# A change to a kernel

A Trainium2 kernel in Tile for eight cores. Each change is traced through the code before it is run; then its result is given, and at the end why.

## The inputs

From the reference program:

~~~python
kernel_name = 'mk_xattn_ffn_d1_seqx_r4_ccf8cf'
~~~

The reference program's inputs, by name, type and shape, before any split over the cores:

~~~text
x: bfloat16 [4, 512, 512]
ctx_1024: bfloat16 [4, 512, 256]
L0_xattn_in_proj_w: bfloat16 [512, 256]
L0_xattn_conv_w: bfloat16 [512, 4]
L0_xattn_conv_b: bfloat16 [512]
L0_xattn_x_proj_w: bfloat16 [48, 512]
L0_xattn_dt_proj_w: bfloat16 [512, 16]
L0_xattn_dt_proj_b: bfloat16 [512]
L0_xattn_A_log: bfloat16 [512, 16]
L0_xattn_D: bfloat16 [512]
L0_ffn_w_gate: bfloat16 [2048, 512]
L0_ffn_w_up: bfloat16 [2048, 512]
L0_ffn_w_down: bfloat16 [512, 2048]
~~~

## The kernel

This version passes the check below. Parts that the changes do not touch are left out, as marked.

~~~python
import concourse.bass as bass
from concourse import mybir
F32 = mybir.dt.float32
BF = mybir.dt.bfloat16
AF = mybir.ActivationFunctionType
ALU = mybir.AluOpType
PSUM = bass.MemoryType.PSUM
P = 128
L = 512
NS = 16
CH = 128
NCH = L // CH
SEG = CH + 2
HN = 8
CHUNKS = [(c * 128, 128) for c in range(4)]
NK = len(CHUNKS)
LAST = NK - 1
TOK = 64
# ... lines 19 to 31 stand in the diff
HC_ENG = {(1, 1): 'DVE', (15, 1): 'DVE', (4, 1): 'DVE', (2, 0): 'DVE', (14, 0): 'DVE', (6, 1): 'DVE', (11, 0): 'DVE', (0, 0): 'DVE', (10, 1): 'DVE', (12, 1): 'DVE', (9, 0): 'DVE'}
SPLIT = (0, 1, 2, 5, 8, 9, 11, 13, 14, 15)
BM_POOL = {8: -25, 5: 5, 2: 0, 6: -40, 1: 5, 14: 5}
GT_ENG = {3: 'DVE', 2: 'DVE'}
NPASS = [2, 2, 2, 4]
SILU = (2, 3)
FPRIO = [80, -380, 150, 210]
HEAD = [-180, -60, 120, -640]
class Task:
    def __init__(self, eng, dur, fn, deps, prio, lat, dma, ring, tmin, nolat, seq):
        self.eng, self.dur, self.fn, self.deps, self.prio = eng, dur, fn, deps, prio
        self.lat, self.dma, self.ring, self.tmin, self.nolat, self.seq = lat, dma, ring, tmin, nolat, seq
        self.start = self.done = None
class Ring:
# ... lines 46 to 49 left out
    def ready(self):
# ... lines 51 to 53 left out
        if any(r.start is None for r in readers):
            return None
        return max(r.done for r in readers)
class Sched:
    def __init__(self, filler=None):
        self.left, self.n, self.filler, self.cols = [], 0, filler, {}
    def pe_time(self, at, cols, count=True):
        while cols > 0:
            k = int((at + T0) // TICK)
            busy = self.cols.get(k - 1, 0) >= 3060
            rate = 1 / 0.833 if not busy else 1.95 if self.cols.get(k - 2, 0) >= 3060 else 2.4
            room = (k + 1) * TICK - T0 - at
# ... lines 66 to 68 left out
            at += n / rate
            cols -= n
        return int(at) + 1
    def fill(self, at):
        if self.filler is None or at < FILL_FROM:
            return
        while at - self.free["PE"] > 350:
            self.filler()
            self.free["PE"] = self.pe_time(self.free["PE"], 128)
    def ring(self, n):
        return Ring(n)
    def add(self, eng, dur, fn, deps, prio, lat=None, dma=None, ring=None, tmin=0, nolat=()):
        self.n += 1
        t = Task(eng, dur, fn, list(deps), prio, LAT if lat is None else lat, dma, ring, tmin, list(nolat), self.n)
        self.left.append(t)
        return t
    def ready(self, t):
        r = t.tmin
        for d in t.deps:
            if d.start is None:
                return None
            r = max(r, d.done + (0 if d in t.nolat else SAME if d.eng == t.eng and not d.dma else d.lat))
        if t.ring is not None:
            k = t.ring.ready()
            if k is None:
# ... lines 94 to 96 left out
    def run(self):
        free = self.free = dict(START)
        log = []
        while self.left:
            first, cand = {}, []
            for t in self.left:
                r = self.ready(t)
                if r is not None:
                    at = max(r, free[t.eng])
                    cand.append((at, t))
                    first[t.eng] = min(first.get(t.eng, at), at)
            pick = {}
            for at, t in cand:
                if at <= first[t.eng] + PATIENCE:
                    key = (t.prio, at, t.seq)
                    if t.eng not in pick or key < pick[t.eng][0]:
                        pick[t.eng] = (key, at, t)
            _, t = min((at, t.seq) for _, at, t in pick.values())
            at, t = next((at, x) for _, at, x in pick.values() if x.seq == t)
            t.start = at
            if t.eng == "PE":
                self.fill(at)
                t.dur = self.pe_time(at, t.dur / 0.833) - at
            free[t.eng] = at + t.dur
            t.done = at + t.dur
            if t.dma:
                free["DMA"] = max(free["DMA"], t.done + OFF[t.eng]) + t.dma
                t.done = free["DMA"]
            if t.ring is not None:
                t.ring.order.append(t)
# ... lines 127 to 131 left out
EPS = 1e-5
GROUPS = [list(range(8))]
def input_shard_spec():
    bat = ("core_a", "core_b")
    all8 = ("core_a", "core_b", "hbm")
    return {
# ... lines 138 to 140 left out
        "L0_xattn_dt_proj_b": ("hbm",),
        "L0_xattn_A_log": ("hbm", None),
        "L0_xattn_D": ("hbm",),
        "L0_ffn_w_gate": (all8, None),
# ... lines 145 to 147 left out
def kernel(tc, ins, outs):
    nc = tc.nc
    V, S, G, T, SP = nc.vector, nc.scalar, nc.gpsimd, nc.tensor, nc.sync
    out = outs[0]
    from contextlib import ExitStack
    with ExitStack() as es:
# ... lines 154 to 156 left out
        py = es.enter_context(tc.tile_pool(name="py", bufs=2, space=PSUM))
        pf = es.enter_context(tc.tile_pool(name="pf", bufs=1, space=PSUM))
# ... lines 159 to 161 left out
        def t(shape, dt, name):
            return sb.tile(shape, dt, name=name)
        def tp(shape, dt, name):
            return pr.tile(shape, dt, name=name)
        def flat(x):
            return x[:].rearrange("p a b -> p (a b)")
        wgT = t([P, 8, 4 * 256], BF, "wgT")
        wuT = t([P, 8, 4 * 256], BF, "wuT")
        wdT = t([P, 8, 2 * 512], BF, "wdT")
        wgs = t([P, 4, 256], BF, "wgs")
        wus = t([P, 4, 256], BF, "wus")
        wds = t([P, 2, 512], BF, "wds")
        xsend = [t([P, 8, ln // 4], BF, f"xsend{c}") for c, (_, ln) in enumerate(CHUNKS)]
        xrecv = [t([P, 8, ln // 4], BF, f"xrecv{c}") for c, (_, ln) in enumerate(CHUNKS)]
        osend = [t([TOK, 512], BF, f"osend{c}") for c in range(NK)]
        orecv = [t([TOK, 8, 512], BF, f"orecv{c}") for c in range(NK)]
        shared = [wgT[:], wuT[:], wdT[:]] + [a[:] for a in xrecv] + [a[:] for a in orecv]
        ctx_sb = tp([P, 4, 256], BF, "ctx_sb")
        W_sb = tp([P, 4, 256], BF, "W_sb")
        cw_sb = tp([P, 4, 4], BF, "cw_sb")
        cb_sb = tp([P, 4], BF, "cb_sb")
# ... lines 183 to 189 stand in the diff
        wg_sb = tp([P, 2, 512], BF, "wg_sb")
        wu_sb = t([P, 2, 512], BF, "wu_sb")
        wd_sb = t([P, 4, 256], BF, "wd_sb")
        ctx_src = ins["ctx_1024"][0].rearrange("(lb p) d -> p lb d", p=P)
        ones = t([P, P], BF, "ones")
        onesd = t([P, P], BF, "onesd")
        ident = t([P, P], BF, "ident")
        V.memset(ones[:], 1.0)
        G.affine_select(
            out=ident[:], in_=ones[:], compare_op=ALU.is_equal, fill=0.0, base=0,
            pattern=[[-1, P]], channel_multiplier=1,
# ... lines 201 to 224 stand in the diff
        nsem = 3 + 2 * NK
        cc = es.enter_context(tc.collective(replica_groups=GROUPS, shared_outs=shared, sems=nsem))
        sems = list(cc.sems)
        def bcast(dst, src, sem, **kw):
            inc = cc.remote_dma_broadcast_einops(dst, src, remote_sem=sem, **kw)
            cc.wait_inc(sem, inc, acquire=[dst])
# ... lines 231 to 236 stand in the diff
        V.memset(xin[:, :, 0:3], 0.0)
        NAB = 4
        abuf = [t([P, HN, SEG], F32, f"abuf{i}") for i in range(NAB)]
        bbuf = [t([P, HN, SEG], BF, f"bbuf{i}") for i in range(NAB)]
        for i in range(NAB):
            G.memset(abuf[i][:, :, 0:2], 0.0)
            G.memset(bbuf[i][:, :, 0:2], 0.0)
        mhalf = t([P, 2], F32, "mhalf")
# ... lines 245 to 256 stand in the diff
        ctxT = tp([P, 2, L], BF, "ctxT")
        WT = tp([P, 2, 512], BF, "WT")
        diagw = tp([P, 4, 4, P], BF, "diagw")
        xpT = tp([P, 4, P], BF, "xpT")
        dtT = tp([P, 256], BF, "dtT")
        u = tp([P, 4, L], BF, "u")
        xdbl = t([P, L], BF, "xdbl")
        delta = t([P, 2, L], F32, "delta")
        du = t([P, 2, L], BF, "du")
        uown = t([P, 2, L], BF, "uown")
# ... lines 267 to 276 stand in the diff
            if e2 == 0:
                S.copy(dst, src)
            else:
                V.tensor_copy(dst, src)
# ... lines 281 to 397 stand in the diff
        def exps(j, lo=0, hi=HN):
            c, et, hf = j // 4, (j % 4) // 2, j % 2
            for n in range(lo, hi):
                nn = hf * HN + n
                src = delta[:, et, c * CH:(c + 1) * CH]
                dst = abuf[j % NAB][:, n, 2:]
                S.activation(dst, src, AF.Exp, scale=Aneg[:, et, nn:nn + 1])
        def bcv(buf, g):
            c, et, n0, nn = slots_[g]
            l0, ln = CHUNKS[c]
            return buf[:, (l0 // CH) % 3, n0:n0 + nn, l0 % CH:l0 % CH + ln]
        def bmul(g, eng, half=None):
            c, et, n0, nn = slots_[g]
            l0, ln = CHUNKS[c]
            lo, hi = (0, nn) if half is None else (half * nn // 2, (half + 1) * nn // 2)
# ... lines 413 to 419 stand in the diff
        wgv = wgT[:].rearrange("p r (d h) -> p r d h", d=4)
        wuv = wuT[:].rearrange("p r (d h) -> p r d h", d=4)
        wdv = wdT[:].rearrange("p r (h d) -> p r h d", h=2)
        def mk_diagD():
            for et in range(2):
                V.tensor_scalar(diagD[:, et, :], ident[:], D_sb[:, et:et + 1], None, ALU.mult)
        pr_es.close()
        wk = es.enter_context(tc.tile_pool(name="wk", bufs=2, reuse_waits="tile"))
        def centred(c):
            r = xrecv[c]
# ... lines 430 to 433 left out
            T.matmul(xcp[:], ident[:], flat(r), start=True, stop=False)
            for j in range(4):
                T.matmul(xcp[:], nonesd[:], rt(j).unsqueeze(2).to_broadcast([P, 4, 4, tk]), start=False, stop=j == 3)
# ... lines 437 to 439 left out
        def squares(xcp, tk):
            sq = wk.tile([P, 4, 4 * tk], BF, name="sq", tag="sq")
            S.activation(sq[:].rearrange("p d (b t) -> p b d t", b=4), xcp[:], AF.Square)
            xcn = wk.tile([P, 4, 4, tk], BF, name="xcn", tag="xcn")
            S.copy(flat3(xcn), flat3(xcp))
            return sq, xcn
        def scaled(xcn, rb, tk):
            xn = wk.tile([P, 4, 4, tk], BF, name="xn", tag="xn")
            V.tensor_tensor(xn[:], xcn[:], rb.rearrange("p (b t) -> p b t", b=4).unsqueeze(2).to_broadcast([P, 4, 4, tk]), ALU.mult)
            return xn
        def proj(ps, wv, xn, blocks):
            for i, H in enumerate(blocks):
                for d in range(4):
                    T.matmul(ps[:, i, :], wv[:, H // 2, d, (H % 2) * P:(H % 2 + 1) * P], xn[:, :, d, :], start=d == 0, stop=d == 3)
        def down(o, gt, tok, blocks, last):
            for i, H in enumerate(blocks):
                for d in range(4):
                    T.matmul(
                        o[:, :, d, :], wdv[:, H // 2, H % 2, d * P:(d + 1) * P], gt[:, i * tok:(i + 1) * tok],
                        start=False, stop=last and d == 3 and i == len(blocks) - 1,
                    )
        def residual(o, c):
            T.matmul(o[:], ident[:], flat(xrecv[c]), start=True, stop=False)
        def gather(c):
            bcast(orecv[c][:], osend[c][:], sems[3 + NK + c], repeat="R p f -> S p R f")
        def store(c):
            l0, ln = CHUNKS[c]
            tk = ln // 8
            SP.dma_start(
                out=out[:, l0:l0 + ln, :].rearrange("b (t R) d -> b t (R d)", R=8),
                in_=orecv[c][:].rearrange("p R d -> p (R d)"),
            )
        ybank = py.tile([P, 4, CH], F32, name="ybank", tag="y")
        fbank = py.tile([P, 512], F32, name="fbank", tag="y")
        sch = Sched(lambda: T.matmul(fbank[:, 0:P], ones[:], ident[:], start=True, stop=True))
        add = sch.add
        hcs, ys, hh, st_ = {}, {}, {}, {}
        ring_h, ring_hc, ring_y, ring_pp = sch.ring(3), sch.ring(3), sch.ring(4), sch.ring(2)
        ring_g, ring_u, ring_o = sch.ring(2), sch.ring(1), sch.ring(1)
        rings_wk = {}
# ... lines 480 to 506 stand in the diff
        def mk_late2(c, b, bdeps, cdeps):
            tb = add("SP", 360, lambda: load_bc(c, 0), [b] + bdeps, prio(BC_AT[c], 1), dma=1589, lat=1000)
            tc_ = add("SP", 360, lambda: load_bc(c, 1), [b] + cdeps, prio(BC_AT[c], 2), dma=1589, lat=1000)
            t_bc[c] = ([tb], [tc_])
        def do_scan(g, lo, hi):
            a, b = abv(g)
            if lo == 0:
                hh[g] = wk.tile([P, HN, SEG], BF, name="h", tag="h", bufs=3)
            V.tensor_tensor_scan(
                hh[g][:, lo:hi, :].rearrange("p n s -> p (n s)"), a[:, lo:hi, :].rearrange("p n s -> p (n s)"),
                b[:, lo:hi, :].rearrange("p n s -> p (n s)"), 0.0, ALU.mult, ALU.add,
            )
        def do_hc(g, part, eng):
            c, et, n0, nn = slots_[g]
            if part == 0:
                hcs[g] = wk.tile([P, nn, CHUNKS[c][1]], BF, name="hc", tag="hc", bufs=3)
            lo, hi = part * nn // 2, (part + 1) * nn // 2
            eng.tensor_tensor(hcs[g][:, lo:hi, :], hh[g][:, lo:hi, 2:], bcv(Cbc, g)[:, lo:hi, :], ALU.mult)
        def do_carry(g):
            c, et, n0, nn = slots_[g]
            ln = CHUNKS[c][1]
            h = hh[g]
            G.tensor_copy(bbuf[g % NAB][:, :, 1], h[:, :, ln + 1])
        def do_acc(g, part):
            c, et, n0, nn = slots_[g]
            l0, ln = CHUNKS[c]
            if n0 == 0 and part == 0:
                ys[c, et] = ybank[:, (2 * c + et) % 4, 0:ln]
                T.matmul(ys[c, et], diagD[:, et, :], uown[:, et, l0:l0 + ln], start=True, stop=False)
            lo, hi = part * nn // 2, (part + 1) * nn // 2
            for n in range(lo, hi):
                T.matmul(ys[c, et], ident[:], hcs[g][:, n, :], start=False, stop=n0 + n == NS - 1)
        def do_gate1(c, et):
            l0, ln = CHUNKS[c]
            gt = st_["gt", c, et] = wk.tile([P, ln], BF, name="gt", tag="gt")
            V.tensor_tensor(
                gt[:].rearrange("p (s t) -> p s t", s=8), ys[c, et].rearrange("p (t s) -> p s t", s=8),
                sz[:, et, l0:l0 + ln].rearrange("p (t s) -> p s t", s=8), ALU.mult,
            )
        def do_gate2(c, et, eng=V):
            l0, ln = CHUNKS[c]
            eng.tensor_tensor(
                xsend[c][:].rearrange("p s (e t) -> p s e t", e=2)[:, :, et, :],
                st_["gt", c, et][:].rearrange("p (s t) -> p s t", s=8),
                xT[:, et, l0:l0 + ln].rearrange("p (s t) -> p s t", s=8), ALU.add,
            )
        lsrc = {}
        t_a2a = {}
        for g in range(NB):
# ... lines 556 to 571 stand in the diff
            else:
                t_bm[g] = [add("DVE", 602, lambda g=g: bmul(g, V), bd, prio(g, -12), tmin=tb0)]
            cr = [t_carry[g - 4]] if g >= 4 else []
            ns = 2 if g in SPLIT else 1
            t_scan[g] = []
            for k in range(ns):
                lo, hi = k * HN // ns, (k + 1) * HN // ns
                t_scan[g].append(add(
                    "DVE", 49 + int((hi - lo) * SEG / .48), lambda g=g, lo=lo, hi=hi: do_scan(g, lo, hi),
                    ed[lo // 2:hi // 2] + t_bm[g] + cr + (t_scan[g][-1:]), prio(g), ring=ring_h if k == 0 else None, nolat=t_scan[g][-1:],
                ))
            t_hc[g] = []
            for part in range(2):
                e = HC_ENG.get((g, part), "POOL")
# ... lines 586 to 592 stand in the diff
                t_carry[g] = add("POOL", 151, lambda g=g: do_carry(g), [t_scan[g][-1]], prio(g, 1))
                rel.append(t_carry[g])
            ring_h.release(t_scan[g][0], rel)
            first = n0 == 0
            for part in range(2):
                d = [t_hc[g][part]] + ([t_dD] + t_acc.get(g - 1, []) if first and part == 0 else [t_acc[g][0]] if part else t_acc[g - 1])
                t_acc.setdefault(g, []).append(add(
                    "PE", int(.833 * ln * (nn // 2 + (first and part == 0))), lambda g=g, part=part: do_acc(g, part), d, prio(g, -200),
                    ring=ring_y if first and part == 0 else None,
                ))
                if first and part == 0:
                    ystart = t_acc[g][0]
            ring_hc.release(t_hc[g][0], t_acc[g])
            if n0 + nn == NS:
                if c in GATE_POOL:
                    g1 = add("DVE", 70 + int(1.04 * ln), lambda c=c, et=et: do_gate1(c, et), t_acc[g], prio(g, GATE_OFF), ring=wring("gt"))
                    ring_y.release(ystart, [g1])
                    g2 = add("POOL", 381, lambda c=c, et=et: do_gate2(c, et, G), [g1, t_xT], prio(g, -50))
                    wring("gt").release(g1, [g2])
                else:
                    g2 = add("DVE", 270 + int(1.74 * ln), lambda c=c, et=et: (do_gate1(c, et), do_gate2(c, et)), t_acc[g] + [t_xT], prio(g, GATE_OFF), ring=wring("gt"))
                    wring("gt").release(g2, [g2])
                    ring_y.release(ystart, [g2])
                t_gate[c, et] = g2
                if et == 1:
                    t_a2a[c] = add(
# ... lines 619 to 625 stand in the diff
            tk = CHUNKS[c][1] // 8
            tok = 4 * tk
            f = tok / 64
            npass = NPASS[c]
            nblk = 16 // npass
            W = nblk * tok
            s = {}
            cnt = [0]
            def p(head=False):
                cnt[0] += 1
                return (pr0 if not head else HEAD[c]) + cnt[0] * .01
            def wt(key, shape, dt=BF, tag=None, bufs=None):
                s[key] = wk.tile(shape, dt, name=tag or key, tag=tag or key, **({"bufs": bufs} if bufs else {}))
                return s[key]
# ... lines 640 to 642 left out
            a_xcp = add("PE", int(.833 * 1280 * f), f_xcp, pdma, p(True), ring=ring_pp)
            def f_sq():
                S.activation(wt("sq", [P, 4, tok])[:].rearrange("p d (b t) -> p b d t", b=4), s["xcp"][:], AF.Square)
            a_sq = add("ACT", int(264 * f), f_sq, [a_xcp], p(True), ring=wring("sq"))
            def f_xcn():
                S.copy(flat3(wt("xcn", [P, 4, 4, tk])), flat3(s["xcp"]))
            a_xcn = add("ACT", int(264 * f), f_xcn, [a_xcp], p(True), ring=wring("xcn"))
            ring_pp.release(a_xcp, [a_sq, a_xcn])
            def f_var():
                s["var"] = pp.tile([P, tok], F32, name="var", tag="pro")
                for i in range(4):
                    T.matmul(s["var"][0:tok, 0:1], s["sq"][:, i, :], onesd[:, 0:1], start=i == 0, stop=i == 3)
            a_var = add("PE", 120, f_var, [a_sq], p(True), ring=ring_pp)
            wring("sq").release(a_sq, [a_var])
            def f_vee():
                S.activation(wt("vee", [tok, 1], F32)[:], s["var"][0:tok, 0:1], AF.Identity, bias=epst[0:tok, 0:1])
            a_vee = add("ACT", 145, f_vee, [a_var], p(True), ring=wring("vee"))
            ring_pp.release(a_var, [a_vee])
            def f_rs():
                G.tensor_tensor(wt("dg", [tok, 1])[:], s["vee"][:], mhalf[0:tok, 0:1], ALU.pow)
            a_dg = add("POOL", 505, f_rs, [a_vee], p(True), ring=wring("dg"))
            wring("vee").release(a_vee, [a_dg])
            def f_rb():
                s["rb"] = pp.tile([P, tok], F32, name="rb", tag="pro")
                T.matmul(s["rb"][:], s["dg"][:, 0:1].to_broadcast([tok, P]), ident[0:tok, 0:tok], start=True, stop=True)
            a_rb = add("PE", 60, f_rb, [a_dg], p(True), ring=ring_pp)
            wring("dg").release(a_dg, [a_rb])
            def f_xn():
                s["xn"] = scaled(s["xcn"], s["rb"][:], tk)
            a_xn = add("DVE", int(70 + 267 * f), f_xn, [a_rb, a_xcn], p(True), ring=wring("xn"))
            ring_pp.release(a_rb, [a_xn])
            wring("xcn").release(a_xcn, [a_xn])
            def f_proj(kind, q, part):
                half = nblk // 2
                if part == 0:
                    if kind == "g":
                        s[kind, q] = pf.tile([P, nblk, tok], F32, name="g", tag="g", bufs=2)[:]
                    elif npass == 4 and q % 2:
                        s[kind, q] = ybank[:, q // 2 * 2:q // 2 * 2 + 2, :].rearrange("p a (b k) -> p (a b) k", k=tok)
                    else:
                        s[kind, q] = pf.tile([P, nblk, tok], F32, name="up", tag="u")[:]
                for i in range(part * half, part * half + half):
                    H = q * nblk + i
                    wv = wgv if kind == "g" else wuv
                    for d in range(4):
                        T.matmul(
                            s[kind, q][:, i, :], wv[:, H // 2, d, (H % 2) * P:(H % 2 + 1) * P], s["xn"][:, :, d, :], start=d == 0, stop=d == 3,
# ... lines 690 to 692 left out
            def f_th(q):
                S.activation(wt(("th", q), [P, W], tag="fth")[:], fl(s["g", q]), AF.Tanh, scale=0.5)
            def f_uc(q):
                S.activation(wt(("uc", q), [P, W], tag="uc")[:], fl(s["u", q]), AF.Copy, scale=0.5)
            def f_sg(q):
                V.scalar_tensor_tensor(wt(("sg", q), [P, W], tag="sg")[:], s["th", q][:], 1.0, fl(s["g", q]), ALU.add, ALU.mult)
            def f_gt(q, e):
                e.tensor_tensor(wt(("gated", q), [P, W], tag="gated")[:], s["sg", q][:], s["uc", q][:], ALU.mult)
            def f_silu(q):
                S.activation(wt(("sg", q), [P, W], tag="sg")[:], fl(s["g", q]), AF.Silu)
            def f_gu(q):
                V.tensor_tensor(wt(("gated", q), [P, W], tag="gated")[:], s["sg", q][:], fl(s["u", q]), ALU.mult)
            last_proj = []
            a_gt = {}
            for q in range(npass):
                pj = {}
                for kind, rg in (("g", ring_g), ("u", ring_u)):
                    n_pe = int(nblk // 2 * 4 * tok * .833)
# ... lines 711 to 717 stand in the diff
                    last_proj.append(b)
                act = int(52 + W * .833)
                if c in SILU:
                    a_sg = add("ACT", act, lambda q=q: f_silu(q), [pj["g"][1], t_tab], p(), ring=wring("sg"))
                    ring_g.release(pj["g"][0], [a_sg])
                    a_gt[q] = add("DVE", 70 + int(W * 1.04), lambda q=q: f_gu(q), [a_sg, pj["u"][1]], p(), ring=wring("gated"))
# ... lines 724 to 730 stand in the diff
                ring_g.release(pj["g"][0], [a_sg])
                wring("fth").release(a_th, [a_sg])
                e = GT_ENG.get(c, "POOL")
                a_gt[q] = add(e, 1107 if e == "POOL" else 335, lambda q=q, e=e: f_gt(q, G if e == "POOL" else V), [a_sg, a_uc], p(), ring=wring("gated"))
                wring("sg").release(a_sg, [a_gt[q]])
                wring("uc").release(a_uc, [a_gt[q]])
            wring("xn").release(a_xn, last_proj)
            def f_down(q, part):
                if q == 0 and part == 0:
                    s["o"] = pf.tile([P, 4, 4, tk], F32, name="o", tag="o")
                    residual(s["o"], c)
                half = nblk // 2
                for i in range(part * half, part * half + half):
                    H = q * nblk + i
                    for d in range(4):
                        T.matmul(
# ... lines 747 to 750 left out
            for q in range(npass):
                ds = []
                for part in range(2):
                    x = add(
                        "PE", n_pe + (220 if prev is None else 0), lambda q=q, part=part: f_down(q, part),
                        [a_gt[q], t_wd2] + ([prev] if prev else []), p(), ring=ring_o if prev is None else None, nolat=[prev] if prev else [],
                    )
                    if prev is None:
                        o_first = x
                    prev = x
                    ds.append(x)
                wring("gated").release(a_gt[q], ds)
            def f_x3():
                wt("x3", [P, 4, tok])
                S.copy(s["x3"][:].rearrange("p d (b t) -> p d b t", b=4), s["o"][:].rearrange("p b d t -> p d b t"))
            a_x3 = add("ACT", 264, f_x3, [prev], p(), ring=wring("x3"))
            ring_o.release(o_first, [a_x3])
            def f_tr():
                s["tr"] = pp.tile([P, 512], BF, name="tr", tag="pro")
                for d in range(4):
                    T.transpose(s["tr"][0:tok, d * P:(d + 1) * P], s["x3"][:, d, :], ident[:])
            a_tr = add("PE", 430, f_tr, [a_x3], p(), ring=ring_pp)
            wring("x3").release(a_x3, [a_tr])
            a_os = add("ACT", 478, lambda: S.copy(osend[c][:], s["tr"][0:tok, :]), [a_tr], p())
            ring_pp.release(a_tr, [a_os])
            a_ga = add("POOL", 60, lambda: gather(c), [a_os], p(), dma=1460, lat=330)
            t_out.append(add("SP", 360, lambda: store(c), [a_ga], p(), dma=1456, lat=1400))
# ... lines 778 to 780 left out
~~~

## The check

Each version is built for the chip and then run in the instruction-level simulator with its race detector on. The run must end, and the outputs must be finite and agree with the reference within bounds. A version can fail by a data race, a semaphore race, a deadlock, NaN or inf, wrong values, a read of memory that it has not written, or a refusal by the build. The simulator fills memory that was never written with NaN and refuses most reads of bytes that still belong to an earlier tile. Tile gives a tile its slot at its first write; tiles of one tag take their slots in the order in which the code first writes them, while other ready work may be reordered; a deadlock over slots is found when the kernel is built.

## Change 1, to the kernel above

~~~diff
--- before.py
+++ after.py
@@ -19,13 +19,15 @@
 LAT = 180
 TICK = 3413.3
 T0 = 8408
-FILL_FROM = 36000
+FILL_FROM = 30000
 OFF = {"POOL": 350, "SP": 1000}
 PATIENCE = 300
 GATE_OFF = -270
 GATE_POOL = (0, 1, 2, 3)
 SAME = 100
-START = {"ACT": 18120, "DVE": 17600, "POOL": 12000, "PE": 15300, "SP": 15000, "DMA": 23840}
+START = {"ACT": 13000, "DVE": 13200, "POOL": 12600, "PE": 13000, "SP": 13000, "DMA": 18000}
+BC_T = [13500, 14300, 15600, 17400, 19000]
+R_PRIO = [5, 12, 20, 25, 60]
 W_PRIO = [-45, 85, -35]
 BC_AT = {2: -20, 3: -20}
 EXP_OFF = 10
@@ -183,7 +185,7 @@
         xp_sb = tp([P, 512], BF, "xp_sb")
         dtw_sb = tp([P, 2, P], BF, "dtw_sb")
         al_sb = tp([P, 2, NS], BF, "al_sb")
-        dtb_sb = tp([P, 2], BF, "dtb_sb")
+        dtb_sb = tp([1, 256], BF, "dtb_sb")
         D_sb = t([P, 2], BF, "D_sb")
         xz = tp([P, 2, L], BF, "xz")
         xc = t([P, 4, 256], BF, "xc")
@@ -201,24 +203,25 @@
         )
         G.memset(xp_sb[:], 0.0)
         G.memset(dtw_sb[:], 0.0)
-        S.preload_act_table_set("exp_and_others")
+        hx = S.snap(S.partition_id() % 2)
+        S.preload_act_table_set("silu_and_others")
+        S.dma_start(
+            out=xz[:], in_=ins["x"][0][bass.ds(hx * 256, 256), :].rearrange("(et p) l -> p et l", p=P)
+        )
         SP.dma_start(out=W_sb[:], in_=ins["L0_xattn_in_proj_w"][:, :].rearrange("(et p) d -> p et d", p=P))
         SP.dma_start(out=cw_sb[:], in_=ins["L0_xattn_conv_w"][:, :].rearrange("(et p) k -> p et k", p=P))
         SP.dma_start(out=ctx_sb[:], in_=ctx_src)
-        SP.dma_start(out=al_sb[:], in_=ins["L0_xattn_A_log"][:, :].rearrange("(et p) n -> p et n", p=P))
-        SP.dma_start(out=wg_sb[:], in_=ins["L0_ffn_w_gate"][:, :].rearrange("(hb p) d -> p hb d", p=P))
         SP.dma_start(out=xp_sb[0:48, :], in_=ins["L0_xattn_x_proj_w"][:, :])
         SP.dma_start(out=cb_sb[:], in_=ins["L0_xattn_conv_b"][:].rearrange("(et p) -> p et", p=P))
         SP.dma_start(out=dtw_sb[:, :, 0:16], in_=ins["L0_xattn_dt_proj_w"][:, :].rearrange("(et p) r -> p et r", p=P))
-        SP.dma_start(out=dtb_sb[:], in_=ins["L0_xattn_dt_proj_b"][:].rearrange("(et p) -> p et", p=P))
-        hs = SP.snap(SP.partition_id() % 2)
-        SP.dma_start(
-            out=xz[:], in_=ins["x"][0][bass.ds(hs * 256, 256), :].rearrange("(et p) l -> p et l", p=P)
-        )
+        SP.dma_start(out=dtb_sb[:], in_=ins["L0_xattn_dt_proj_b"][:].unsqueeze(0))
+        SP.dma_start(out=al_sb[:], in_=ins["L0_xattn_A_log"][:, :].rearrange("(et p) n -> p et n", p=P))
+        SP.dma_start(out=wg_sb[:], in_=ins["L0_ffn_w_gate"][:, :].rearrange("(hb p) d -> p hb d", p=P))
         hv = V.snap(V.partition_id() % 2)
         SP.dma_start(out=wu_sb[:], in_=ins["L0_ffn_w_up"][:, :].rearrange("(hb p) d -> p hb d", p=P))
         SP.dma_start(out=wd_sb[:], in_=ins["L0_ffn_w_down"][:, :].rearrange("(db p) h -> p db h", p=P))
         SP.dma_start(out=D_sb[:], in_=ins["L0_xattn_D"][:].rearrange("(et p) -> p et", p=P))
+        hs = SP.snap(SP.partition_id() % 2)
         SP.dma_start(
             out=xc[:], in_=ins["x"][0][:, bass.ds(hs * 256, 256)].rearrange("(lb p) e -> p lb e", p=P)
         )
@@ -231,6 +234,8 @@
         V.memset(onesd[:], 1.0 / 512.0)
         epst = t([P, 1], F32, "epst")
         V.memset(epst[:], EPS)
+        onef = t([P, 1], F32, "onef")
+        V.memset(onef[:], 1.0)
         nonesd = t([P, P], BF, "nonesd")
         V.memset(nonesd[:], -1.0 / 512.0)
         xin = tp([P, 4, 3 + L], BF, "xin")
@@ -245,12 +250,12 @@
         G.memset(mhalf[:], -0.5)
         nb = [0]
         slots = [(pp, "pro"), (pp, "pro"), (py, "y"), (py, "y"), (pf, "g"), (pf, "g"), (pf, "u"), (pf, "o")]
-        def bank(shape, dt):
-            pool, tag = slots[nb[0] % 8]
-            nb[0] += 1
+        def bank(shape, dt, at=None):
+            pool, tag = slots[nb[0] % 8 if at is None else at]
+            nb[0] += at is None
             return pool.tile(shape, dt, name="bk_" + tag, tag=tag, bufs=2 if tag == "g" else None)
-        def transposes(blocks, ncols=1024):
-            ps = bank([P, ncols], BF)
+        def transposes(blocks, ncols=1024, at=None):
+            ps = bank([P, ncols], BF, at)
             for i, blk in enumerate(blocks):
                 T.transpose(ps[:, i * P:(i + 1) * P], blk, ident[:])
             return ps
@@ -267,10 +272,17 @@
         Bbc = t([P, 3, NS, CH], BF, "Bbc")
         Cbc = t([P, 3, NS, CH], BF, "Cbc")
         bc_dram = nc.dram_tensor("bc_dram", [NCH, 32, CH], BF)
-        HL = 256
+        LA, LR = 128, 384
+        aA = t([P, 2, LA], F32, "aA")
+        aR = t([P, 2, LR], F32, "aR")
         wps = bank([P, P], F32)
         for i in range(26):
             T.matmul(wps[:], ones[:], ones[:], start=True, stop=True)
+        def taps(eng, et):
+            for k in range(4):
+                eng.tensor_scalar(diagw[:, et, k, :], ident[:], cw_sb[:, et, k:k + 1], None, ALU.mult)
+        taps(G, 3)
+        taps(V, 0)
         for e2 in range(2):
             ps = transposes([W_sb[:, et, db * P:(db + 1) * P] for db in range(2) for et in (2 * e2, 2 * e2 + 1)], 512)
             dst, src = WT[:, :, e2 * 256:e2 * 256 + 256], ps[:].rearrange("p (a b) -> p a b", a=2)
@@ -281,117 +293,125 @@
         for lh in range(2):
             ps = transposes([ctx_sb[:, lb, db * P:(db + 1) * P] for db in range(2) for lb in range(2 * lh, 2 * lh + 2)], 512)
             dst, src = ctxT[:, :, lh * 256:lh * 256 + 256], ps[:].rearrange("p (a b) -> p a b", a=2)
-            if lh == 1:
-                S.copy(dst, src)
-            else:
-                V.tensor_copy(dst, src)
-        def taps(eng, et):
-            for k in range(4):
-                eng.tensor_scalar(diagw[:, et, k, :], ident[:], cw_sb[:, et, k:k + 1], None, ALU.mult)
-        taps(V, 0)
+            S.copy(dst, src)
         taps(V, 1)
-        taps(G, 3)
+        taps(V, 2)
+        cb_f = t([P, 4], F32, "cb_f")
+        V.tensor_copy(cb_f[:], cb_sb[:])
         aexp = t([P, 2, NS], F32, "aexp")
         Aneg = t([P, 2, NS], F32, "Aneg")
-        S.activation(aexp[:], al_sb[:], AF.Exp)
-        G.tensor_scalar(Aneg[:], aexp[:], -1.0, None, ALU.mult)
-        def inproj(l0):
-            for e2 in range(2):
-                ps = bank([P, 2, HL], F32)
-                for e in range(2):
-                    et = 2 * e2 + e
-                    for db in range(2):
-                        T.matmul(ps[:, e, :], WT[:, db, et * P:(et + 1) * P], ctxT[:, db, l0:l0 + HL], start=db == 0, stop=db == 1)
-                dst = xin[:, 2 * e2:2 * e2 + 2, 3 + l0:3 + l0 + HL]
-                if e2 == 0:
-                    S.copy(dst, ps[:])
-                else:
-                    V.tensor_copy(dst, ps[:])
-        cb_f = t([P, 4], F32, "cb_f")
-        def conv(l0, e2):
-            ps = bank([P, 2, HL], F32)
-            for e in range(2):
-                et = 2 * e2 + e
+        def inproj_a():
+            ps = bank([P, 4, LA], F32)
+            for et in range(4):
+                for db in range(2):
+                    T.matmul(ps[:, et, :], WT[:, db, et * P:(et + 1) * P], ctxT[:, db, 0:LA], start=db == 0, stop=db == 1)
+            S.copy(xin[:, 0:2, 3:3 + LA], ps[:, 0:2, :])
+            V.tensor_copy(xin[:, 2:4, 3:3 + LA], ps[:, 2:4, :])
+        def inproj_r(et):
+            ps = bank([P, LR], F32)
+            for db in range(2):
+                T.matmul(ps[:], WT[:, db, et * P:(et + 1) * P], ctxT[:, db, LA:L], start=db == 0, stop=db == 1)
+            if et % 2 == 0:
+                S.copy(xin[:, et, 3 + LA:3 + L], ps[:])
+            else:
+                V.tensor_copy(xin[:, et, 3 + LA:3 + L], ps[:])
+        def conv_a():
+            ps = bank([P, 4, LA], F32)
+            for et in range(4):
                 for k in range(4):
-                    T.matmul(ps[:, e, :], diagw[:, et, k, :], xin[:, et, l0 + k:l0 + k + HL], start=k == 0, stop=k == 3)
-            for e in range(2):
-                et = 2 * e2 + e
-                S.activation(u[:, et, l0:l0 + HL], ps[:, e, :], AF.Silu, bias=cb_f[:, et:et + 1])
-        inproj(0)
-        taps(V, 2)
-        inproj(256)
-        S.preload_act_table_set("silu_and_others")
-        V.tensor_copy(cb_f[:], cb_sb[:])
-        ps = transposes([wg_sb[:, hb, db * P:(db + 1) * P] for db in range(4) for hb in range(2)])
-        V.tensor_copy(flat(wgs), ps[:])
-        bcast(wgT[:], flat(wgs), sems[0], repeat="R p f -> S p R f")
+                    T.matmul(ps[:, et, :], diagw[:, et, k, :], xin[:, et, k:k + LA], start=k == 0, stop=k == 3)
+            for et in range(4):
+                S.activation(u[:, et, 0:LA], ps[:, et, :], AF.Silu, bias=cb_f[:, et:et + 1])
+        def conv_r(et):
+            ps = bank([P, LR], F32)
+            for k in range(4):
+                T.matmul(ps[:], diagw[:, et, k, :], xin[:, et, LA + k:L + k], start=k == 0, stop=k == 3)
+            S.activation(u[:, et, LA:L], ps[:], AF.Silu, bias=cb_f[:, et:et + 1])
+        def xproj(l0, l1):
+            ps = bank([P, l1 - l0], F32)
+            for et in range(4):
+                T.matmul(ps[:], xpT[:, et, :], u[:, et, l0:l1], start=et == 0, stop=et == 3)
+            V.tensor_copy(xdbl[:, l0:l1], ps[:])
+        def dtproj(ps, et, l0, l1):
+            n = (l1 - l0) // P
+            T.matmul(ps, dtT[:, et * P:(et + 1) * P], xdbl[:, l0:l1], start=True, stop=False)
+            T.matmul(
+                ps.rearrange("p (a b) -> p a b", a=n), dtb_sb[:, et * P:(et + 1) * P],
+                ones[0:1, :].unsqueeze(1).to_broadcast([1, n, P]), start=False, stop=True,
+            )
+        def own(l0, l1):
+            V.tensor_copy(uown[:, :, l0:l1], u[:, bass.ds(hv * 2, 2), l0:l1])
+        def bounce(c):
+            SP.dma_start(out=bc_dram[c, :, :], in_=xdbl[16:48, c * CH:(c + 1) * CH])
+        def load_bc(c, which, n0=0, n1=NS):
+            buf, k = (Cbc, NS) if which else (Bbc, 0)
+            SP.dma_start(out=buf[:, c % 3, n0:n1, :], in_=bc_dram[c, k + n0:k + n1, :].partition_broadcast(P))
+        def sp_min(a, ps):
+            V.tensor_scalar(a, ps, 30.0, None, ALU.min)
+        def sp_exp(a):
+            S.activation(a, a, AF.Exp)
+        def sp_ln(a):
+            S.activation(a, a, AF.Ln, bias=onef[:, 0:1])
+        def sp_end(d, ps, a):
+            V.tensor_tensor(d, ps, a, ALU.max)
+        def mkdu(l0, l1, eng):
+            eng.tensor_tensor(du[:, :, l0:l1], delta[:, :, l0:l1], uown[:, :, l0:l1], ALU.mult)
         st = t([P, 2, 6], F32, "st")
         mv = t([P, 2, 2], F32, "mv")
-        for et in range(2):
-            V.bn_stats(st[:, et, :], xz[:, et, :])
-        for et in range(2):
-            V.bn_aggr(mv[:, et, :], st[:, et, :])
         ve = t([P, 2], F32, "ve")
         rstd = t([P, 2], F32, "rstd")
-        V.tensor_scalar(ve[:], mv[:, :, 1], EPS, None, ALU.add)
-        G.tensor_tensor(rstd[:], ve[:], mhalf[:, 0:2], ALU.pow)
+        nbias = t([P, 2], F32, "nbias")
+        sz = t([P, 2, L], BF, "sz")
+        inproj_a()
+        inproj_r(0)
+        inproj_r(1)
         ps = transposes([xp_sb[:, et * P:(et + 1) * P] for et in range(4)], 512)
         V.tensor_copy(flat(xpT), ps[:])
         ps = transposes([dtw_sb[:, et, :] for et in range(2)], 256)
         V.tensor_copy(dtT[:], ps[:])
-        zt = xz
-        sz = t([P, 2, L], BF, "sz")
-        dtb_f = t([P, 2], F32, "dtb_f")
-        V.tensor_copy(dtb_f[:], dtb_sb[:])
-        conv(0, 0)
-        conv(0, 1)
-        conv(256, 0)
-        def xproj(l0):
-            ps = bank([P, HL], F32)
-            for et in range(4):
-                T.matmul(ps[:], xpT[:, et, :], u[:, et, l0:l0 + HL], start=et == 0, stop=et == 3)
-            V.tensor_copy(xdbl[:, l0:l0 + HL], ps[:])
-        def bounce(src, c0):
-            SP.dma_start(
-                out=bc_dram[c0:c0 + 2, :, :].rearrange("c n l -> n c l"), in_=src.rearrange("n (c l) -> n c l", c=2),
-            )
-        def dtproj(l0):
-            ps = bank([P, 2, HL], F32)
-            for et in range(2):
-                T.matmul(ps[:, et, :], dtT[:, et * P:(et + 1) * P], xdbl[:, l0:l0 + HL], start=True, stop=True)
-            return ps
-        def softplus(ps, l0):
-            for et in range(2):
-                S.activation(delta[:, et, l0:l0 + HL], ps[:, et, :], AF.Softplus, bias=dtb_f[:, et:et + 1])
-        def own(l0):
-            V.tensor_copy(uown[:, :, l0:l0 + HL], u[:, bass.ds(hv * 2, 2), l0:l0 + HL])
-        def mkdu(l0):
-            V.tensor_tensor(du[:, :, l0:l0 + HL], delta[:, :, l0:l0 + HL], uown[:, :, l0:l0 + HL], ALU.mult)
-        def load_bc(c, which):
-            if which == 0:
-                SP.dma_start(out=Bbc[:, c % 3, :, :], in_=bc_dram[c, 0:16, :].partition_broadcast(P))
-            else:
-                SP.dma_start(out=Cbc[:, c % 3, :, :], in_=bc_dram[c, 16:32, :].partition_broadcast(P))
+        conv_a()
+        V.bn_stats(st[:, 0, :], xz[:, 0, :])
+        inproj_r(2)
+        inproj_r(3)
+        conv_r(0)
+        xproj(0, LA)
+        bounce(0)
+        load_bc(0, 0, 0, 8)
+        load_bc(0, 0, 8, 16)
+        load_bc(0, 1)
+        conv_r(1)
+        dtA = bank([P, 2, LA], F32)
         for et in range(2):
-            V.tensor_scalar(zt[:, et, :], xz[:, et, :], mv[:, et, 0:1], rstd[:, et:et + 1], ALU.subtract, ALU.mult)
-        xproj(0)
-        bounce(xdbl[16:48, 0:256], 0)
-        load_bc(0, 0)
-        load_bc(0, 1)
+            dtproj(dtA[:, et, :], et, 0, LA)
+        V.bn_stats(st[:, 1, :], xz[:, 1, :])
+        sp_min(aA[:], dtA[:])
+        for et in range(2):
+            V.bn_aggr(mv[:, et, :], st[:, et, :])
+        V.tensor_scalar(ve[:], mv[:, :, 1], EPS, None, ALU.add)
+        G.tensor_tensor(rstd[:], ve[:], mhalf[:, 0:2], ALU.pow)
+        own(0, LA)
+        V.scalar_tensor_tensor(nbias[:], mv[:, :, 0], -1.0, rstd[:], ALU.mult, ALU.mult)
+        conv_r(2)
+        conv_r(3)
+        for et in range(2):
+            S.activation(sz[:, et, :], xz[:, et, :], AF.Silu, scale=rstd[:, et:et + 1], bias=nbias[:, et:et + 1])
+        S.preload_act_table_set("natural_log_exp_and_others")
+        xproj(LA, L)
+        own(LA, L)
+        bounce(1)
         load_bc(1, 0)
         load_bc(1, 1)
-        S.activation(flat(sz), flat(zt), AF.Silu)
-        conv(256, 1)
-        S.preload_act_table_set("softplus")
-        pe0 = dtproj(0)
-        xproj(256)
-        pe1 = dtproj(256)
-        softplus(pe0, 0)
-        softplus(pe1, 256)
-        S.preload_act_table_set("exp_and_others")
-        own(0)
-        own(256)
-        mkdu(0)
+        dtR = [bank([P, LR], F32, at=6 + et) for et in range(2)]
+        for et in range(2):
+            dtproj(dtR[et][:], et, LA, L)
+        ps = transposes([wg_sb[:, hb, db * P:(db + 1) * P] for db in range(4) for hb in range(2)])
+        V.tensor_copy(flat(wgs), ps[:])
+        S.activation(aexp[:], al_sb[:], AF.Exp)
+        G.tensor_scalar(Aneg[:], aexp[:], -1.0, None, ALU.mult)
+        sp_exp(aA[:])
+        sp_ln(aA[:])
+        sp_end(delta[:, :, 0:LA], dtA[:], aA[:])
+        mkdu(0, LA, V)
         slots_ = [(c, et, hf * HN, HN) for c in range(NCH) for et in range(2) for hf in range(2)]
         def abv(g):
             return abuf[g % NAB][:], bbuf[g % NAB][:]
@@ -413,7 +433,6 @@
             eng.tensor_tensor(
                 abv(g)[1][:, lo:hi, 2:], du[:, et, l0:l0 + ln].unsqueeze(1).to_broadcast([P, hi - lo, ln]), bcv(Bbc, g)[:, lo:hi, :], ALU.mult,
             )
-        mkdu(256)
         xT = t([P, 2, L], BF, "xT")
         xd2 = t([P, 2, CH], BF, "xd2")
         diagD = t([P, 2, P], BF, "diagD")
@@ -480,27 +499,36 @@
         def wring(tag, n=2):
             return rings_wk.setdefault(tag, sch.ring(n))
         NB = len(slots_)
-        def pe_transposes(key, blocks):
+        def pe_transposes(key, blocks, at):
             def fn():
-                st_[key] = transposes(blocks)
+                st_[key] = transposes(blocks, at=at)
             return fn
-        t_wu0 = add("PE", 870, pe_transposes("wu", [wu_sb[:, hb, db * P:(db + 1) * P] for db in range(4) for hb in range(2)]), [], -30)
-        t_wd0 = add("PE", 870, pe_transposes("wd", [wd_sb[:, db, hb * P:(hb + 1) * P] for hb in range(2) for db in range(4)]), [], -29)
-        t_xt0 = add("PE", 870, pe_transposes("xT", [xc[:, lb, et * P:(et + 1) * P] for et in range(2) for lb in range(4)]), [], -28)
+        t_wu0 = add("PE", 870, pe_transposes("wu", [wu_sb[:, hb, db * P:(db + 1) * P] for db in range(4) for hb in range(2)], 4), [], -30)
+        t_wd0 = add("PE", 870, pe_transposes("wd", [wd_sb[:, db, hb * P:(hb + 1) * P] for hb in range(2) for db in range(4)], 5), [], -29)
+        t_xt0 = add("PE", 870, pe_transposes("xT", [xc[:, lb, et * P:(et + 1) * P] for et in range(2) for lb in range(4)], 0), [], -28)
         t_wu1 = add("ACT", 947, lambda: S.copy(flat(wus), st_["wu"][:]), [t_wu0], W_PRIO[0])
         t_wd1 = add("ACT", 947, lambda: S.copy(flat(wds), st_["wd"][:]), [t_wd0], W_PRIO[1])
         t_xT = add("ACT", 947, lambda: S.copy(
             flat(xT).rearrange("p (c s t) -> p c s t", s=8, t=16), st_["xT"][:].rearrange("p (c t s) -> p c s t", s=8, t=16),
         ), [t_xt0], W_PRIO[2])
-        t_wu2 = add("POOL", 60, lambda: bcast(wuT[:], flat(wus), sems[1], repeat="R p f -> S p R f"), [t_wu1], -20, dma=5825, lat=330)
         t_dD = add("DVE", 326, mk_diagD, [], 2)
+        t_ab = [add("DVE", 468, lambda et=et: sp_min(aR[:, et, :], dtR[et][:]), [], R_PRIO[0]) for et in range(2)]
+        t_se = add("ACT", 692, lambda: sp_exp(aR[:]), t_ab, R_PRIO[1])
+        t_sl = add("ACT", 692, lambda: sp_ln(aR[:]), [t_se], R_PRIO[1])
+        t_dl = [add("DVE", 470, lambda et=et: sp_end(delta[:, et, LA:L], dtR[et][:], aR[:, et, :]), [t_sl], R_PRIO[2]) for et in range(2)]
+        t_du = add("POOL", 1640, lambda: mkdu(LA, L, G), t_dl, R_PRIO[3])
+        t_tanh = add("ACT", 1283, lambda: S.preload_act_table_set("exp_and_others"), [t_sl], R_PRIO[4])
         t_exp, t_bm, t_scan, t_hc, t_carry, t_acc, t_gate = {}, {}, {}, {}, {}, {}, {}
         t_bc = {0: ([], []), 1: ([], [])}
         prio = lambda g, d=0: 10 * g + d
+        def mk_wg2():
+            a = add("POOL", 60, lambda: bcast(wgT[:], flat(wgs), sems[0], repeat="R p f -> S p R f"), [t_hc[1][0]], -20, dma=5825, lat=330)
+            b = add("POOL", 60, lambda: bcast(wuT[:], flat(wus), sems[1], repeat="R p f -> S p R f"), [t_wu1, a], -20, dma=5825, lat=330, nolat=[a])
+            return a, b
         def mk_wd2():
             return add("POOL", 60, lambda: bcast(wdT[:], flat(wds), sems[2], repeat="R p f -> S p R f"), [t_wd1, t_a2a[0]], -20, dma=5825, lat=330)
         def mk_late(c):
-            free = [] if c == 2 else [t_wd2]
+            free = [t_wu2] if c == 2 else [t_wd2]
             a = add("POOL", 230, lambda: G.tensor_copy(xd2[:, c % 2, :], xdbl[:, c * CH:(c + 1) * CH]), free, prio(BC_AT[c]), tmin=0)
             b = add("SP", 360, lambda: SP.dma_start(out=bc_dram[c, :, :], in_=xd2[16:48, c % 2, :]), [a], prio(BC_AT[c]), dma=46, lat=550)
             return b
@@ -556,16 +584,19 @@
             c, et, n0, nn = slots_[g]
             l0, ln = CHUNKS[c]
             ch = l0 // CH
+            if g == 2:
+                t_wg2, t_wu2 = mk_wg2()
             if g == 4:
                 t_wd2 = mk_wd2()
             if g in (8, 12):
                 b = mk_late(ch)
                 old = [x for x in range(4)] if ch == 3 else []
                 mk_late2(ch, b, [y for x in old for y in t_bm[x]], [y for x in old for y in t_hc[x]])
-            dep = [t_scan[g - 4][-1]] if g >= 4 else []
+            dep = [t_scan[g - 4][-1]] + t_dl if g >= 4 else []
             ed = t_exp[g] = [add("ACT", 586, lambda g=g, k=k: exps(g, 2 * k, 2 * k + 2), dep, prio(g, EXP_OFF)) for k in range(4)]
             bd = ([t_scan[g - 4][-1]] if g >= 4 else []) + t_bc[ch][0]
-            tb0 = 20060 if g < 4 else 23250 if g < 8 else 0
+            bd += [t_du] if g >= 4 else []
+            tb0 = BC_T[g % 2] if g < 4 else BC_T[3] if g < 8 else 0
             if g in BM_POOL:
                 b1 = add("POOL", 1107, lambda g=g: bmul(g, G, 0), bd, prio(g, BM_POOL[g]), tmin=tb0)
                 t_bm[g] = [b1, add("POOL", 1107, lambda g=g: bmul(g, G, 1), bd + [b1], prio(g, BM_POOL[g]), tmin=tb0, nolat=[b1])]
@@ -586,7 +617,7 @@
                 t_hc[g].append(add(
                     e, 1107 if e == "POOL" else 335, lambda g=g, part=part, e=e: do_hc(g, part, G if e == "POOL" else V),
                     [t_scan[g][0 if part == 0 else -1]] + t_bc[ch][1] + ([t_hc[g][0]] if part else []), prio(g, 3), ring=ring_hc if part == 0 else None,
-                    tmin=22000 if g < 4 else 24900 if g < 8 else 0, nolat=[t_hc[g][0]] if part else [],
+                    tmin=BC_T[2] if g < 4 else BC_T[4] if g < 8 else 0, nolat=[t_hc[g][0]] if part else [],
                 ))
             rel = list(t_hc[g])
             if g < 12:
@@ -619,7 +650,7 @@
                         "POOL", 60, lambda c=c: bcast(xrecv[c][:], xsend[c][:], sems[3 + c], rearrange="R p S f -> S p R f"),
                         [t_gate[c, 0], t_gate[c, 1]], prio(g, -50), dma=180, lat=330,
                     )
-        t_tab = add("ACT", 1283, lambda: S.preload_act_table_set("silu_and_others"), [y for x in t_exp.values() for y in x], -100)
+        t_tab = add("ACT", 1283, lambda: S.preload_act_table_set("silu_and_others"), [t_tanh] + [y for x in t_exp.values() for y in x], -100)
         W_RDY = [t_wu2, t_wd2]
         t_out = []
         def build_ffn(c, pr0):
@@ -711,7 +742,7 @@
                     on_y = kind == "u" and npass == 4 and q % 2
                     a = add(
                         "PE", n_pe, lambda kind=kind, q=q: f_proj(kind, q, 0),
-                        [a_xn] + ([t_wu2] if kind == "u" else []) + ([t_gate[LAST, 0], t_gate[LAST, 1]] if on_y else []), p(), ring=None if on_y else rg,
+                        [a_xn] + [t_wu2 if kind == "u" else t_wg2] + ([t_gate[LAST, 0], t_gate[LAST, 1]] if on_y else []), p(), ring=None if on_y else rg,
                     )
                     b = add("PE", n_pe, lambda kind=kind, q=q: f_proj(kind, q, 1), [a], p(), nolat=[a])
                     pj[kind] = (a, b)
@@ -724,7 +755,7 @@
                     wring("sg").release(a_sg, [a_gt[q]])
                     ring_u.release(pj["u"][0], [a_gt[q]])
                     continue
-                a_th = add("ACT", act, lambda q=q: f_th(q), [pj["g"][1]], p(), ring=wring("fth"))
+                a_th = add("ACT", act, lambda q=q: f_th(q), [pj["g"][1], t_tanh], p(), ring=wring("fth"))
                 a_uc = add("ACT", act, lambda q=q: f_uc(q), [pj["u"][1]], p(), ring=wring("uc"))
                 ring_u.release(pj["u"][0], [a_uc])
                 a_sg = add("DVE", 602, lambda q=q: f_sg(q), [a_th], p(), ring=wring("sg"))
~~~

### Trace

1. The diff, in order.
   - Constants: `FILL_FROM` and `START` change; `BC_T` and `R_PRIO` are new.
   - `dtb_sb` goes from [P, 2] to [1, 256].
   - `xz` is loaded from the ACT queue with `hx`; the other loads are reordered and `hs` moves down. The first table set is now silu.
   - `onef` is new.
   - `bank` and `transposes` take `at`.
   - `HL` becomes `LA, LR = 128, 384`; `aA` and `aR` are new; the taps move up.
   - The prologue is rewritten: `inproj_a/r`, `conv_a/r`, `xproj`, `dtproj` with a bias matmul, softplus as min/exp/ln/max, `sz` by scale and bias.
   - The late `mkdu(256)` goes.
   - New tasks: `t_ab`, `t_se`, `t_sl`, `t_dl`, `t_du`, `t_tanh`, `mk_wg2`.
   - Dependencies and `tmin` values change in the scan loop, the FFN and `t_tab`.

2. Loads. `dtb_sb` receives `[:].unsqueeze(0)`. The old "(et p) -> p et" view with p=128 shows 256 elements, so [1, 256] fits and `dtb_sb[:, et*P:(et+1)*P]` holds the same bias. `hx` is snapped on S before `S.dma_start`, and `hs` on SP before the `xc` load. `hv` still precedes `own`. All names are defined before use.

3. PSUM slots, `nb` by hand.
   - wps 0, WT 1 and 2, ctxT 3 and 4, `inproj_a` 5, `inproj_r(0)` 6, `inproj_r(1)` 7.
   - xpT 0, dtT 1, `conv_a` 2, `inproj_r(2)` 3, `inproj_r(3)` 4, `conv_r(0)` 5, `xproj(0)` 6, `conv_r(1)` 7.
   - `dtA` 0, `conv_r(2)` 1, `conv_r(3)` 2, `xproj(LA)` 3, then `dtR` at 6 and 7 without counting, wg 4.
   - Tasks: wu 4, wd 5, xT 0.
   - The largest tile is [P, 4, 128] F32, 2048 bytes, exactly one bank. `dtR` takes 1536 bytes.

4. Can a slot cycle form in the prologue? Tag "u" is written as `inproj_r(0)`, `xproj(0)`, `dtR[0]`. The first two are emptied by S.copy and V.tensor_copy, which need nothing from `dtR`. Tag "o" is `inproj_r(1)`, `conv_r(1)`, `dtR[1]`, likewise. In "pro", `dtA` stays live until `sp_end`. `conv_r(2)` takes the other slot, and xT can reuse that one after its Silu. In "y", `ybank` and `fbank` follow `conv_r(3)` and `xproj(LA)`, both with printed readers. No cycle there.

5. Does an FFN tile of tag "u" or "o" get traced ahead of `dtR`'s last read? `ring_u` and `ring_o` do not know of `dtR`. The "u" projection needs `a_xn`, hence `t_a2a[0]`, both gates of chunk 0 and the scan of g=3. `t_ab` has priority 5. `t_se` and `t_sl` have 12, behind the exps of g=0 (10) and ahead of those of g=1 (20) and g=3 (40). `t_dl` on DVE has 20 against 30 for scan g=3, which waits for exps(3). The projection also waits for `t_wu2`, itself behind `t_wg2` with 5825 of DMA time, and carries priority near 80. So `t_dl` is traced first, and the slot is released by earlier work.

6. Tag "g": wg, wu, wd, then FFN tiles. `t_wd1` has ACT priority 85 and could be traced late. Its copy depends only on the wd transposes, never on a "g" tile, so other ready work lets it run. It closes.

7. Convolution edges. `conv_a` reads xin columns k to k+127, at most 130; `inproj_a` writes 3 to 130 and 0:3 is memset. `conv_r` reads 128+k to 511+k, at most 514; `inproj_r` writes 131 to 514 and 128 to 130 come from `inproj_a`. Each `inproj_r(et)` precedes its `conv_r(et)`. Taps 3, 0, 1 and 2 and `cb_f` all precede `conv_a`.

8. One bank, two readers: `inproj_a` is read by S and V in disjoint columns. The Trainium skill's PSUM page says two engines reading one bank and quadrant collide. Both reads are on one tile, so Tile's same-bank serialization within a tensor orders them. The four groups of one bank run one after another, so `start=True` clearing the bank's bits harms no open group.

9. `dtproj`. The first matmul is `start=True, stop=False`. The bias matmul has K=1: lhsT [1, 128], rhs ones [1, n, 128], n=1 for `dtA` and 3 for `dtR`. The output reshaped as "p (a b)" with b=128 gives 128 or 384 columns, which match. Is the group for et=0 in `dtA` closed before et=1 clears the bits? Yes, the loop completes both matmuls per et, and PSUM writes land in issue order. Does K=1 beside K=128 count as different row tiles? The Trainium skill's collision concerns different row tiles of one tiling mode; both operands here start at partition 0, so no second row position is used.

10. Softplus. `min(x, 30)`, exp, ln(1·a+1) with `onef` set to 1.0, then max(x, a). For x at most 30, ln(1+e^x) exceeds x; above 30 the max returns x. exp(30) is about 1e13, finite. `sp_end` has one PSUM and one SBUF input, legal for DVE. `mkdu(LA, L, G)` touches SBUF only. `aA` and `aR` are written by `sp_min` before exp.

11. `sz`. `nbias = (mean * -1) * rstd`, and Silu(rstd·x + nbias) is the old normalised value through Silu, without a BF rounding. `rstd` is traced before `nbias`, and both `bn_stats` before `bn_aggr`.

12. Tables. Silu calls precede the preload of natural_log_exp, which the Trainium skill lists with both exp and ln. The `aexp`, `sp_exp`, `sp_ln` and early exps therefore fit it. `t_tanh` follows `t_sl`, and `f_th` depends on `t_tanh`. `t_tab` depends on `t_tanh`, so silu is not overwritten by a later exp preload.

13. B and C. `bounce(0)` writes bc_dram[0] from xdbl columns 0 to 127, written by `xproj(0, LA)`. The loads take rows 0:8, 8:16 and 16:32. `bounce(1)` follows `xproj(LA, L)`. Chunks 2 and 3 go through `xd2` in `mk_late`, whose columns `xproj(LA, L)` has filled. Full coverage.

14. Who writes delta and du before each read? g=0 to 3 read columns 0 to 127, written by `sp_end` and `mkdu(0, LA, V)`. For g=4, exps carry `+ t_dl` and bmul carries `t_du`; g=15 is the same. `bd` is a fresh list, so `+=` does not alter `t_bc`. `own` covers both ranges before the `u` pool closes; the late tasks use no tile from `tp(...)`.

15. Broadcasts. `mk_wg2` runs at g=2, when `t_hc[1]` exists. Both results exist before `mk_late` at g=8 and before `W_RDY`. The semaphores are sems[0], [1] and [2], then 3+c and 3+NK+c, still distinct among 3+2·NK. The g projection now depends on `t_wg2`, so wgT is traced after its arrival. `t_wg2` depends on `t_hc[1][0]`, which depends on no FFN task, so no cycle.

16. Space. Persistent growth is `aA` 1024, `aR` 3072 and a few bytes; `dtb_sb` adds about 508. The visible persistent tiles come to about 172,000 bytes and the prologue pool to about 28,300, near 200,300 of about 208 KiB. `wk`, about 25,000, takes the prologue pool's place. It fits, by more than 5 KiB.

17. Weighing. The riskiest new access is `dtR` held in the single "u" and "o" slots across the scheduler's reordering. The chain `a_xn` → `t_a2a[0]` → scan of g=3, with `t_dl` at priority 20, closes it. Next is delta beyond column 128, closed by `+ t_dl if g >= 4`. No step left a fault; the forecast is a pass.

Verdict before the run: it passes the check (chance of passing: 86 in 100).

### Result

The version passed the check.

## Why change 1 passed

A near version deadlocked:

~~~text
concourse.bass_interp.DeadlockException: Deadlock detected!
Tile bk_u_464 (needed by I-465, InstMatmult from kernel.py::260) is waiting for a slot of tag 'u' of pool 'pf' (bufs=1); all of that tag's slots are held by bk_u_418.
If the tiles on a line above must be live at the same time, raise bufs= for their tag or give some of them another tag.
Core 0, ins I-466, InstMatmult from kernel.py::260 deadlocked waiting for instruction I-465, InstMatmult from kernel.py::260 to start in instruction I-466
Core 0, ins I-467, InstMatmult from kernel.py::260 deadlocked waiting for instruction I-465, InstMatmult from kernel.py::260 to start in instruction I-467
[cut]
~~~

From that version to this one (the hunks that bear on the fault; 3 others are left out):

~~~diff
--- before.py
+++ after.py
@@ -255,6 +255,6 @@
             nb[0] += at is None
             return pool.tile(shape, dt, name="bk_" + tag, tag=tag, bufs=2 if tag == "g" else None)
-        def transposes(blocks, ncols=1024):
-            ps = bank([P, ncols], BF)
+        def transposes(blocks, ncols=1024, at=None):
+            ps = bank([P, ncols], BF, at)
             for i, blk in enumerate(blocks):
                 T.transpose(ps[:, i * P:(i + 1) * P], blk, ident[:])
@@ -500,11 +500,11 @@
             return rings_wk.setdefault(tag, sch.ring(n))
         NB = len(slots_)
-        def pe_transposes(key, blocks):
+        def pe_transposes(key, blocks, at):
             def fn():
-                st_[key] = transposes(blocks)
+                st_[key] = transposes(blocks, at=at)
             return fn
-        t_wu0 = add("PE", 870, pe_transposes("wu", [wu_sb[:, hb, db * P:(db + 1) * P] for db in range(4) for hb in range(2)]), [], -30)
-        t_wd0 = add("PE", 870, pe_transposes("wd", [wd_sb[:, db, hb * P:(hb + 1) * P] for hb in range(2) for db in range(4)]), [], -29)
-        t_xt0 = add("PE", 870, pe_transposes("xT", [xc[:, lb, et * P:(et + 1) * P] for et in range(2) for lb in range(4)]), [], -28)
+        t_wu0 = add("PE", 870, pe_transposes("wu", [wu_sb[:, hb, db * P:(db + 1) * P] for db in range(4) for hb in range(2)], 4), [], -30)
+        t_wd0 = add("PE", 870, pe_transposes("wd", [wd_sb[:, db, hb * P:(hb + 1) * P] for hb in range(2) for db in range(4)], 5), [], -29)
+        t_xt0 = add("PE", 870, pe_transposes("xT", [xc[:, lb, et * P:(et + 1) * P] for et in range(2) for lb in range(4)], 0), [], -28)
         t_wu1 = add("ACT", 947, lambda: S.copy(flat(wus), st_["wu"][:]), [t_wu0], W_PRIO[0])
         t_wd1 = add("ACT", 947, lambda: S.copy(flat(wds), st_["wd"][:]), [t_wd0], W_PRIO[1])
~~~

The easiest place to break is the pair of `dtR` banks. `dtR = [bank([P, LR], F32, at=6 + et) for et in range(2)]` fills the only slot of tag "u" and of tag "o", and keeps both until `t_dl` runs, after `t_ab`, `t_se` and `t_sl`. The three late transposes are traced with priorities -30, -29 and -28, before those readers. Here `at` sends them to indices 4, 5 and 0: "g", "g" and "pro". The holders there (wg and an older "g" tile, and an older "pro" tile) are read by code traced earlier.

In the near version `transposes(blocks)` took the next index. `nb` stands at 21 after wg, so wu got 5 ("g"), wd 6 ("u") and xT 7 ("o"). The message fits: `bk_u_464`, a transpose tile, waits for the slot of `bk_u_418`, by position `dtR[0]`. The rest of the cycle is likely, since the message is cut. The xT copy has `W_PRIO[2]` = -35 and so is traced on ACT before `t_se` at 12; it needs transposes whose "o" slot `dtR[1]` holds until after `t_se`. The rule, that a tile waits until a slot of its tag is released, comes from the message. Three hunks between the two versions are not printed, so the `at` placement alone is not shown to have been run.

On a chip. No chip run of this version is shown, and a pass in the simulator leaves that open.

The trace in hindsight. The forecast was right. Step 3 recorded the deciding placement, "wu 4, wd 5, xT 0", but never asked what indices 6 and 7 would do. Steps 5 and 17 guarded `dtR` only against FFN tiles, though the nearer danger was the late transposes.

Step 6 is false in "never on a "g" tile": `at=5` is `(pf, "g")`, so the wd transposes fill a "g" tile and first need a slot of that tag freed, by `V.tensor_copy(flat(wgs), ps[:])` or by the copy of the wu tile.

Step 5 leans on left-out lines for `pdma`, and on an assumed `pr0` for "near 80". Step 4 assumes two "pro" slots, whose pool line is left out. The pass settles the slot order and the space, which the build checks, and, in the simulator, the K=1 bias matmul of step 9.

To carry over. When a change keeps a PSUM tile live in a tag with one slot, list every later tile of that tag, including ones a rotating counter places, and check that the holder's last reader is not queued behind work that needs the new tile.
